# A change to a kernel

A Trainium2 kernel in raw Bass for eight cores. Each change is traced through the code before it is run; then its result is given, and at the end why.

## The inputs

From the reference program:

~~~python
kernel_name = 'mk_seq_postln_d4_jaxref_r8_7d17a3'
~~~

The reference program's inputs, by name, type and shape, before any split over the cores:

~~~text
L0_attn_x: float32 [16, 256, 128]
L0_attn_Wq: float32 [128, 128]
L0_attn_bq: float32 [128]
L0_attn_Wdown: float32 [128, 32]
L0_attn_bdown: float32 [32]
L0_attn_Wup: float32 [32, 256]
L0_attn_bup: float32 [256]
L0_attn_Wout: float32 [128, 128]
L0_attn_bout: float32 [128]
L0_ffn_wg1: float32 [128, 32]
L0_ffn_bg1: float32 [32]
L0_ffn_wg2: float32 [32, 8]
L0_ffn_w_in: float32 [8, 128, 256]
L0_ffn_w_out: float32 [8, 256, 128]
L1_attn_w_down_q: float32 [64, 128]
L1_attn_w_down_kv: float32 [64, 128]
L1_attn_w_up_q: float32 [1024, 64]
L1_attn_w_up_k: float32 [1024, 64]
L1_attn_w_up_v: float32 [1024, 64]
L1_attn_w_out: float32 [128, 1024]
L1_attn_ln_scale: float32 [128]
L1_attn_ln_bias: float32 [128]
L1_ffn_g_shared: float32 [128]
L1_ffn_W1_s: float32 [2, 128, 512]
L1_ffn_b1_s: float32 [2, 512]
L1_ffn_W2_s: float32 [2, 512, 128]
L1_ffn_b2_s: float32 [2, 128]
L1_ffn_g_routed: float32 [128]
L1_ffn_W1_r: float32 [8, 128, 512]
L1_ffn_b1_r: float32 [8, 512]
L1_ffn_W2_r: float32 [8, 512, 128]
L1_ffn_b2_r: float32 [8, 128]
L1_ffn_centroids: float32 [128, 8]
L2_attn_in_proj_w: float32 [512, 128]
L2_attn_conv_w: float32 [256, 4]
L2_attn_conv_b: float32 [256]
L2_attn_x_proj_w: float32 [40, 256]
L2_attn_dt_proj_w: float32 [256, 8]
L2_attn_dt_proj_b: float32 [256]
L2_attn_A_log: float32 [256, 16]
L2_attn_D: float32 [256]
L2_attn_out_proj_w: float32 [128, 256]
L2_ffn_shared_w1: float32 [512, 128]
L2_ffn_shared_w2: float32 [128, 512]
L2_ffn_experts_w1: float32 [8, 512, 128]
L2_ffn_experts_w2: float32 [8, 128, 512]
L2_ffn_gate_w: float32 [8, 128]
L3_attn_Wq: float32 [128, 128]
L3_attn_bq: float32 [128]
L3_attn_Wk: float32 [128, 128]
L3_attn_bk: float32 [128]
L3_attn_Wv: float32 [128, 128]
L3_attn_bv: float32 [128]
L3_attn_Wo: float32 [128, 128]
L3_attn_bo: float32 [128]
L3_ffn_w_gate: float32 [352, 128]
L3_ffn_w_up: float32 [352, 128]
L3_ffn_w_down: float32 [128, 352]
~~~

## The kernel

This version passes the check below. Parts that the changes do not touch are left out, as marked.

~~~python
from collections import namedtuple
from contextlib import ExitStack
import concourse.bass as bass
from concourse import mybir
F32, F32R, BF16, I32 = mybir.dt.float32, mybir.dt.float32r, mybir.dt.bfloat16, mybir.dt.int32
ALU = mybir.AluOpType
ACT = mybir.ActivationFunctionType
AX = mybir.AxisListType
P = 128
NCORES = 8
SEQS, T, D = 16, 256, 128
S = SEQS // NCORES
# ... lines 13 to 21 left out
class Room(ExitStack):
# ... lines 23 to 25 left out
    def __call__(self, name, shape, dt=F32):
        return self.enter_context(self.nc.sbuf_tensor(f"{self.tag}_{name}", shape, dt, side=self.side))
class Chain:
    def __init__(self, eng, sem):
        self.eng, self.sem, self.k = eng, sem, 0
# ... lines 31 to 38 left out
class Tail:
    def __init__(self, prog, room, s, out_ps, turn_ps, gain=1, next_eps=None, next_x=None):
        self.nc, self.prog, self.s, self.out_ps, self.turn_ps, self.gain = prog.nc, prog, s, out_ps, turn_ps, gain
        self.x = prog.X[:, s * KC:(s + 1) * KC, :]
        self.cols = slice(s * T, (s + 1) * T)
        def sem(name):
            return prog.semaphore(f"{room.tag}_{name}{s}")
# ... lines 46 to 56 left out
    def dve_stats(self, dve, link):
# ... lines 58 to 60 left out
        if self.next_eps is not None:
            ins = self.nc.vector.tensor_scalar(self.ve[:, KC:], self.mv[:, :, 1], 1.0 + self.next_eps, self.next_eps * LN_EPS,
                                               ALU.mult, ALU.add)
# ... lines 64 to 91 left out
class Fp4:
# ... lines 93 to 106 left out
    def dve_scale(self, link, src, N):
        v, B = self.nc.vector, N // self.BL
        link(v.tensor_reduce(self.am[:, 0:B], self.blocks(src), AX.X, ALU.max, apply_absolute_value=True))
# ... lines 110 to 112 left out
    def dve_scaled(self, link, src, N):
        link(self.nc.vector.tensor_tensor(self.blocks(self.v[:, 0:N]), self.blocks(src), self.wide(self.rsc, N), ALU.mult))
# ... lines 115 to 119 left out
    def dve_code(self, link, N):
        v, far, r = self.nc.vector, self.far[:, 0:N], self.r[:, 0:N]
        link(v.tensor_tensor(r, self.v[:, 0:N], far, ALU.add))
        link(v.tensor_tensor(r, r, far, ALU.subtract))
    def dve_rounded(self, out, lo, hi):
        b = slice(lo // self.BL, hi // self.BL)
        return self.nc.vector.tensor_tensor(self.blocks(out), self.blocks(self.r[:, lo:hi]),
                                            self.sc[:, b].unsqueeze(2).broadcast_to([P, b.stop - b.start, self.BL]), ALU.mult)
class Program:
# ... lines 129 to 131 left out
    def build(self):
        nc = self.nc
        with ExitStack() as c:
# ... lines 135 to 166 left out
            f2_setup, f2 = self.mixture(f2_room, "logits", ACT.Silu, 1, 4, high_by="vector")
# ... lines 168 to 182 left out
    def run(self, main, *setups, over=None):
        nc = self.nc
        def ahead(engine):
            def programs(eng, parts=slice(None)):
# ... lines 187 to 189 left out
        with nc.Block() as block:
            @block.sync
            def _(sp):
                main.sync(sp, ahead("sync"))
            @block.gpsimd
            def _(pool):
# ... lines 196 to 199 left out
            def _(act):
                main.scalar(act, ahead("scalar"))
            @block.tensor
            def _(pe):
                main.tensor(pe, ahead("tensor"))
            @block.vector
            def _(dve):
                main.vector(dve, ahead("vector"))
    def keep_running(self, bank, n):
        for _ in range(n):
# ... lines 210 to 214 left out
    def norm_stats(self, link, y, st, mv, ve, n, eps):
# ... lines 216 to 225 left out
        return v.tensor_scalar(ve, mv[:, :, 1], eps, None, ALU.add)
    def load_x(self, first):
        nc, I = self.nc, self.ins
# ... lines 229 to 232 left out
        def sync(sp):
            sp.dma_start(xt_in, I["xt"]).then_inc(xt_loaded, 16)
            first.sync(sp)
            sp.dma_start(self.idF[:], I["ident"]).then_inc(self.ident_loaded, 16)
            sp.dma_start(self.id2[:], I["ident2"]).then_inc(self.x_loaded, 16)
            sp.wait_ge(self.x_low, 1)
            sp.dma_start(self.X[:], I["x"].rearrange("(n p) d -> p n d", p=P)).then_inc(self.x_loaded, 16)
# ... lines 240 to 254 left out
    def head_attention(self, sb):
        nc, I, ps = self.nc, self.ins, self.ps
        H, DH, DL = 16, 8, 32
        SCALE = 1.0 / float(DH) ** 0.5
        def sem(name):
            return self.semaphore("a0_" + name)
# ... lines 261 to 272 left out
        def setup_sync(sp):
            sp.dma_start(up_in[:], I["a0_up"]).then_inc(up_loaded, 16)
            sp.dma_start(vec[:], I["a0_vec"]).then_inc(vec_loaded, 16)
            sp.dma_start(cs[:], I["a0_cs"]).then_inc(cs_loaded, 16)
            for dst, src in ((wout, "a0_wout"), (bout, "a0_bout"), (one_row, "one_row")):
                sp.dma_start(dst[:], I[src]).then_inc(loaded, 16)
        LOADED = 16 * 3
        def setup_scalar(act, part):
            if part == 0:
                act.dma_start(w_in[:], I["a0_w"]).then_inc(w_loaded, 16)
# ... lines 283 to 295 left out
        def main(load):
# ... lines 297 to 330 left out
            def gpsimd(pool, ahead):
                load.gpsimd(pool)
                for s in range(S):
                    for k in range(2):
                        pool.wait_ge(products[s], k + 1)
                        pool.tensor_tensor(qkv[s][:, k, :], rope_t[s][:, 2 * k, :], rope_t[s][:, 2 * k + 1, :],
                                           ALU.add).then_inc(qk_done[s], 1)
# ... lines 338 to 346 left out
            def scalar(act, ahead):
                load.scalar(act)
                act.wait_ge(vec_loaded, 16)
                for s in range(S):
                    act.wait_ge(lat_ps[s], 1)
                    act.activation(lat_h[s][:], bB[s][0:DL, 0:T], ACT.Identity, bias=vec[0:DL, 2:3]).then_inc(lat_half[s], 1)
# ... lines 353 to 360 left out
                for s in range(S):
                    act.wait_ge(v_ps[s], 1)
                    act.activation(qkv[s][:, 2, :], bB[s][:, T:2 * T], ACT.Identity, bias=vec[:, 5:6]).then_inc(v_done[s], 1)
                ahead(act, slice(0, 1))
                for n in SHIFTED:
                    act.wait_ge(shifted, at(SHIFTED, n))
                    act.activation(pe_[:, n, :, :], s_[:, n, :, :], ACT.Exp, scale=SCALE).then_inc(exp_done, 1)
                    if n == SHIFTED[-2]:
                        ahead(act, slice(1, None))
# ... lines 370 to 374 left out
            def tensor(pe, ahead):
# ... lines 376 to 396 left out
                def raised(s, r, out):
                    cols = slice(r * D, (r + 1) * D)
# ... lines 399 to 476 left out
            def vector(dve, ahead):
# ... lines 478 to 482 left out
                for s in range(S):
                    dve.wait_ge(lat_half[s], 1)
                    v.scalar_tensor_tensor(lat_l[s][:], bB[s][0:DL, 0:T], vec[0:DL, 2:3], lat_h[s][:].bitcast(F32),
                                           ALU.add, ALU.subtract).then_inc(lat_split[s], 1)
                def rope(s, k):
                    bank = (bA, bC)[k]
                    dve.wait_ge((q_ps, k_ps)[k][s], 1)
                    v.scalar_tensor_tensor(rope_t[s][:, 2 * k, :], bank[s][:, 0:T], vec[:, 3 * k:3 * k + 1], cos,
                                           ALU.add, ALU.mult)
                    v.scalar_tensor_tensor(rope_t[s][:, 2 * k + 1, :], bank[s][:, T:2 * T], vec[:, 3 * k + 1:3 * k + 2],
                                           sin, ALU.add, ALU.mult).then_inc(products[s], 1)
# ... lines 494 to 508 left out
                def shift(n):
# ... lines 510 to 513 left out
                    src = score[n].rearrange("p (h g) -> p h g", h=H)
                    if n not in SUMMED_BY_PE:
                        link(v.tensor_reduce(src, prod[:, n, :].rearrange("p (h g d) -> p h g d", h=H, g=H), AX.X, ALU.add))
                    link(v.tensor_reduce(mx[:, n, :], src, AX.X, ALU.max))
                    v.tensor_tensor(s_[:, n, :, :], src, mx[:, n, :].unsqueeze(2).broadcast_to([P, H, H]),
                                    ALU.subtract).then_inc(shifted, 1)
                def pv_products(n):
                    dve.wait_ge(exp_done, at(SHIFTED, n))
                    v.tensor_reduce(den[:, n, :], pe_[:, n, :, :], AX.X, ALU.add).then_inc(dchain, 1)
# ... lines 523 to 529 left out
                    else:
# ... lines 531 to 533 left out
                        v.tensor_reduce(out_view(n), prod[:, n, :].rearrange("p (h d g) -> p h d g", h=H, d=DH), AX.X,
                                        ALU.add).then_inc(dchain, 1)
# ... lines 536 to 538 left out
                def normalise(n):
                    src = out_view(n)
                    if n in BLENT_BY_PE:
                        dve.wait_ge(o_ps, at(BLENT_BY_PE, n))
                        src = tok[n][:, 2 * D:3 * D].rearrange("p (h d) -> p h d", h=H)
                        link(v.tensor_reduce(src, tok[n][:, 0:2 * D].rearrange("p (u h d) -> p h d u", u=2, h=H), AX.X, ALU.add))
                    v.tensor_tensor(on[:, n, :, :], src, rec[:, n, :].unsqueeze(2).broadcast_to([P, H, DH]),
# ... lines 546 to 574 left out
    def mixture(self, sb, router, act_fn, n_shared, ht, rms=False, biases=False, latent=False,
                high_by="scalar"):
        nc, I, ps, tag = self.nc, self.ins, self.ps, sb.tag
        NR = 8
        NE = n_shared + NR
        H = ht * P
        NU = NE * ht
        NB = NTOK
        HP, HR = 4, 4
        small = H <= 2 * P
        RAW, WR = (4, 6) if small else (3, 3)
        EARLY = 4 if small else 2
        GB = 3 if small else 2
        LAG = 3
        GT = {"mlp": 5, "sigmoid": 5, "logits": 4}[router]
        GK = 32
        R = 32 if router == "mlp" else NR
        bH, bO, bG, bR = (0, 1, 2, 6), (3, 4), 5, 7
        bV = bG if router == "mlp" else bR
        def sem(name):
            return self.semaphore(f"{tag}_{name}")
        wr_in, wrh, wrl = sb("wr_in", [P, R]), sb("wrh", [P, R], F32R), sb("wrl", [P, R], F32R)
        rank = sb("rank", [P, NR])
        sel = sb("sel", [2 * GK, NR * P], F32R)
        G = sb("G", [P, NTILE, 2, GK])
        w_in = sb("w_in", [P, RAW, 2 * H])
        w_h, w_l = sb("w_h", [P, WR, 2 * H], F32R), sb("w_l", [P, WR, 2 * H], F32R)
        loads = [(wr_in, "wr"), (rank, "rank")]
        if router == "mlp":
            wg2, bg1 = sb("wg2", [32, NR]), sb("bg1", [32, 1])
            loads += [(wg2, "wg2"), (bg1, "bg1")]
        if biases:
            b1, b2 = sb("b1", [P, NE * ht]), sb("b2", [2 * GK, P])
            b2h, b2l = sb("b2h", [2 * GK, P], F32R), sb("b2l", [2 * GK, P], F32R)
            loads += [(b1, "b1"), (b2, "b2")]
        if rms:
            gains = sb("gains", [P, 2])
            loads += [(gains, "gains")]
        first_loaded = [sem(f"first_expert_loaded{k}") for k in range(RAW)]
# ... lines 614 to 623 stand in the diff
                act.wait_ge(first_loaded[e], 16)
                act.activation(w_h[:, e, :], w_in[:, e, :], ACT.Copy).then_inc(first_high, 1)
            act.wait_ge(wr_loaded, 16 * len(loads))
            if biases:
                act.activation(b2h[:], b2[:], ACT.Copy)
            act.activation(wrh[:], wr_in[:], ACT.Copy).then_inc(wr_high, 1)
        def setup_vector(dve):
            for e in range(EARLY):
                dve.wait_ge(first_loaded[e], 16)
                nc.vector.tensor_copy(w_h[:, e, :], w_in[:, e, :]).then_inc(first_high, 1)
            dve.wait_ge(wr_loaded, 16 * len(loads))
            nc.vector.tensor_copy(wrh[:], wr_in[:]).then_inc(wr_high, 1)
        def setup_gpsimd(pool):
            pool.dma_start(sel[:], I[f"{tag}_sel"]).then_inc(sel_loaded, 16)
            for e in range(EARLY):
                pool.wait_ge(first_high, e + 1)
                pool.tensor_tensor(w_l[:, e, :], w_in[:, e, :], w_h[:, e, :].bitcast(F32), ALU.subtract)
            pool.memset(G[:], 0.0).then_inc(g_set, 1)
            if n_shared:
                pool.wait_ge(g_set, 1)
                pool.memset(G[:, :, 0, 0:n_shared], 1.0)
            pool.wait_ge(wr_high, 1)
            pool.tensor_tensor(wrl[:], wr_in[:], wrh[:].bitcast(F32), ALU.subtract)
            if biases:
                pool.tensor_tensor(b2l[:], b2[:], b2h[:].bitcast(F32), ALU.subtract)
            pool.wait_ge(sel_loaded, 16)
        setup = Engines(setup_sync, setup_gpsimd, *((idle, idle, setup_vector) if high_by == "vector" else
                                                    (setup_scalar, idle, idle)))
        def main():
            V, ta, te, tb_, s1, s2 = (sb(n, [P, NTILE, NR]) for n in ("V", "ta", "te", "tb", "s1", "s2"))
            m1, m2 = sb("m1", [P, NTILE]), sb("m2", [P, NTILE])
# ... lines 655 to 670 left out
            w_loaded = [sem(f"expert_loaded{k}") for k in range(RAW)]
# ... lines 672 to 677 left out
            if rms:
                rh_done, rl_done = sem("rms_high"), sem("rms_low")
# ... lines 680 to 689 left out
            def pieces(k):
                return slice(k // 3, k // 3 + 1) if k and k % 3 == 0 else slice(0)
# ... lines 692 to 696 left out
            def sync(sp, ahead):
                ahead(sp, slice(1, None))
                for e in range(RAW, NE):
                    if e - RAW >= EARLY:
                        sp.wait_ge(w_low, e - RAW - EARLY + 1)
                    sp.dma_start(w_in[:, e % RAW, :], I[f"{tag}_w"][e * P:(e + 1) * P, :]).then_inc(w_loaded[e % RAW], 16)
                ahead(sp, slice(1))
            def gpsimd(pool, ahead):
                def low(e):
                    pool.wait_ge(w_high, e - EARLY + 1)
                    pool.tensor_tensor(w_l[:, e % WR, :], w_in[:, e % RAW, :], w_h[:, e % WR, :].bitcast(F32),
                                       ALU.subtract).then_inc(w_low, 1)
                for e in range(NE):
# ... lines 710 to 712 left out
                    if acc_count(r) > 1 and 0 <= r < NR - 1:
                        pool.wait_ge(o_read, r + 1)
                        pool.wait_ge(acc_done, acc_count(r) - 1)
                        pool.tensor_tensor(acc[:], acc[:], tmp[:, r % 2, :], ALU.add).then_inc(acc_done, 1)
                    for k in range(e * ht, (e + 1) * ht):
                        ahead(pool, pieces(k))
                ahead(pool, slice(1))
                for s in range(S):
                    tail[s].pool(pool)
            def scalar(act, ahead):
                def split(e):
                    if e >= RAW:
                        act.wait_ge(w_loaded[e % RAW], 16 * (e // RAW))
                    if e >= WR:
                        act.wait_ge(o_ps, (e - WR + 1) * ht)
                    act.activation(w_h[:, e % WR, :], w_in[:, e % RAW, :], ACT.Copy).then_inc(w_high, 1)
                if router == "mlp":
                    act.wait_ge(hid_ps, 1)
                    act.activation(hid_r[:], ps[bR][0:32, :], ACT.Gelu, bias=bg1[:, 0:1]).then_inc(hid_kept, 1)
# ... lines 732 to 734 left out
                def rms_high(g):
                    if g:
                        act.wait_ge(rl_done, g)
# ... lines 738 to 742 left out
                for k in range(NU):
# ... lines 744 to 746 left out
                    act.activation(hidden, hidden, act_fn, bias=b1[:, k:k + 1] if biases else 0.0).then_inc(h_act, 1)
# ... lines 748 to 776 left out
                ahead(act, slice(1))
                for s in range(S):
                    if latent:
                        act.wait_ge(tail[s].xt_ps, 1)
                        act.activation(self.XH[:, s * T:(s + 1) * T], act_turn[s][:, 0:T], ACT.Identity, bias=self.latent_ln[:, 1:2],
# ... lines 782 to 784 left out
            def tensor(pe, ahead):
                def hidden(k):
# ... lines 787 to 794 left out
                    s = slice(j * P, (j + 1) * P)
# ... lines 796 to 799 left out
                    if rms and j == 0 and e in (0, n_shared):
                        pe.wait_ge(rl_done, 1 if e == 0 else 2)
                    nc.tensor.matmul(out, high, xl, start=False, stop=True).then_inc(h_ps, 1)
                def route():
# ... lines 804 to 808 left out
                    else:
                        for t in range(NTILE):
                            tile = slice(t * P, (t + 1) * P)
# ... lines 812 to 821 left out
                def gate(r):
# ... lines 823 to 826 left out
                    elif rms:
                        pe.wait_ge(rl_done, 2)
                    nc.tensor.matmul(ps[bG][:], sel[:, r * P:(r + 1) * P], gst[:], start=True, stop=True).then_inc(gbc_ps, 1)
                def outward(k):
# ... lines 831 to 843 left out
                    s = slice(H + j * P, H + (j + 1) * P)
# ... lines 845 to 854 left out
                for k in range(NU + LAG):
# ... lines 856 to 872 left out
                    if k == NU - 1:
                        ahead(pe, slice(1))
                def turn_out(s, src, stop):
                    for t in range(KC):
                        cols = slice(s * T + t * P, s * T + (t + 1) * P)
                        m = nc.tensor.matmul(tail[s].out_ps[:, t * P:(t + 1) * P], src[:, cols], self.idF[:], start=False,
# ... lines 879 to 898 left out
            def vector(dve, ahead):
# ... lines 900 to 929 left out
                def choose_second():
# ... lines 931 to 933 left out
                    link(v.scalar_tensor_tensor(ta[:].rearrange("p t r -> p (t r)"), s1[:].rearrange("p t r -> p (t r)"), -3e38,
                                                vals[:].rearrange("p t r -> p (t r)"), ALU.mult, ALU.add))
                    choose(ta, s2)
                    link(v.tensor_tensor(s1[:], s1[:], s2[:], ALU.add))
                def set_gates():
                    link(v.tensor_tensor(ta[:], te[:], s1[:], ALU.mult))
                    link(v.tensor_reduce(m1[:], (ta if router == "logits" else te)[:], AX.X, ALU.add))
# ... lines 941 to 949 left out
                def gated(r):
# ... lines 951 to 955 left out
                    src = ps[bO[(r + (n_shared > 0)) % 2]]
                    if r == NR - 1:
                        for s in range(S):
                            cols = slice(s * T, (s + 1) * T)
                            v.tensor_tensor(out[:, cols], src[:, cols], gsb[:, r % GB, cols], ALU.mult).then_inc(last_gated, 1)
                        return
                    v.tensor_tensor(out, src[:], gsb[:, r % GB, :], ALU.mult).then_inc(o_read, 1)
# ... lines 963 to 969 left out
                def rms_low(g):
                    dve.wait_ge(rh_done, g + 1)
                    v.scalar_tensor_tensor(RL[:, g, :], ps[bG][:], gains[:, g:g + 1], RH[:, g, :].bitcast(F32),
                                           ALU.mult, ALU.subtract).then_inc(rl_done, 1)
# ... lines 974 to 1009 left out
                ahead(dve, slice(1))
                for s in range(S):
                    tail[s].dve_stats(dve, link)
                def latent_in(s):
                    dve.wait_ge(tail[s].xt_ps, 1)
                    link(v.tensor_scalar(hf[s][:], dve_turn[s][:, 0:T], self.latent_ln[:, 0:1], self.latent_ln[:, 1:2],
                                         ALU.mult, ALU.add))
# ... lines 1017 to 1033 left out
    def latent_attention(self, sb):
        nc, I, ps = self.nc, self.ins, self.ps
        H, DH = 16, 64
# ... lines 1037 to 1044 left out
        LOW, HIGH = slice(0, P // 2), slice(P // 2, P)
# ... lines 1046 to 1050 left out
        def sem(name):
            return self.semaphore("a1_" + name)
# ... lines 1053 to 1062 left out
        def setup_sync(sp):
            for n in range(NUP):
                sp.dma_start(up_in[:, n, :], I["a1_up"][:, n * WU:(n + 1) * WU]).then_inc(up_loaded[n], 16)
            for dst, src in ((wd_in, "a1_wd"), (wout, "a1_wout"), (ln, "a1_ln"), (cs, "a1_cs"), (sel_in, "a1_sel")):
                sp.dma_start(dst[:], I[src]).then_inc(loaded, 16)
# ... lines 1068 to 1087 left out
        def main():
# ... lines 1089 to 1132 left out
            def third(k):
                return slice(k * WIDE, (k + 1) * WIDE)
# ... lines 1135 to 1140 left out
            def sync(sp, ahead):
                sp.dma_start(fw_in[:], I["f3_w"]).then_inc(fw_loaded, 16)
                ahead(sp)
                sp.wait_ge(fw_loaded, 16)
            def gpsimd(pool, ahead):
                for c in range(STEPS):
                    for r in range(2) if c < NG else ():
# ... lines 1148 to 1153 left out
                        pool.tensor_tensor(qk[:, m % RT, :], rt[:, m % RT, 0:T], rt[:, m % RT, T:2 * T], ALU.add).then_inc(add_done, 1)
# ... lines 1155 to 1220 left out
            def tensor(pe, ahead):
                issued = {"values": 0, "turns": 0}
                for i in range(S):
                    cols = slice(i * T, (i + 1) * T)
                    for r in range(2):
                        w = slice(r * P, (r + 1) * P)
                        m = mm3(nc, ps[bLAT[i]][:, r * T:(r + 1) * T], wdh[:, w], wdl[:, w], hh[:, cols], hl[:, cols])
                    m.then_inc(c_ps, 1)
                def project(g, r):
# ... lines 1230 to 1234 left out
                    cols, col = slice(i * T, (i + 1) * T), slice(j * P, (j + 1) * P)
# ... lines 1236 to 1240 left out
                def values(i, k, half):
# ... lines 1242 to 1250 left out
                    t, col = slice(i * T + k * P, i * T + (k + 1) * P), slice(half * 512, (half + 1) * 512)
# ... lines 1252 to 1271 left out
                def scores(g):
# ... lines 1273 to 1281 left out
                    for k in range(KC):
                        kt, cols = slice(k * P, (k + 1) * P), slice(k * T, (k + 1) * T)
# ... lines 1284 to 1381 left out
            def vector(dve, ahead):
                v = nc.vector
                link = Chain(dve, chain)
                for i in range(S):
                    cols = slice(i * T, (i + 1) * T)
# ... lines 1387 to 1440 left out
                    if 0 <= x < NG:
                        maximum(x, 0)
                    if 1 <= c <= NG:
                        q_low(c - 1)
                    if 0 <= x < NG:
                        maximum(x, 1)
                    for n, y in enumerate(weighed_at(c)):
                        if y < 3 * PIECES:
                            quantise(y)
                        normalise(y)
                        if projected_early(c + 1):
                            product(c + 1, n)
                    if c == STATS0:
                        tail[0].dve_stats(dve, link)
                    if c == NORM0:
                        tail[0].dve_next_norm(dve)
                        tail[0].dve_norm(dve)
                    if c == LOW0:
                        tail[0].dve_low(dve)
                    if c == NG + 1:
                        ahead(dve)
                tail[1].dve_stats(dve, link)
                tail[1].dve_norm(dve)
                tail[1].dve_next_norm(dve)
                tail[1].dve_low(dve)
            return Engines(sync, gpsimd, scalar, tensor, vector)
        return setup, main
    def selective_scan(self, sb):
        nc, I, ps = self.nc, self.ins, self.ps
        NST, KCONV, NCH = 16, 4, 2
# ... lines 1471 to 1477 stand in the diff
        xp_w, dt_w, out_w = sb("xp_w", [P, NCH, P]), sb("dt_w", [P, NCH * P]), sb("out_w", [P, NCH, D])
        sel = sb("sel", [64, 2 * NST * P], F32R)
        cw, cvec, a_log, am = sb("cw", [P, NCH, KCONV]), sb("cvec", [P, NCH, 3]), sb("a_log", [P, NCH, NST]), sb("a", [P, NCH, NST])
        w_loaded, loaded, sel_loaded, w_high = (sem("weights_loaded"), sem("constants_loaded"), sem("selectors_loaded"),
                                                sem("weights_high"))
        loads = ((xp_w, "m2_xp"), (dt_w, "m2_dt"), (out_w, "m2_out"), (cw, "m2_cw"), (cvec, "m2_cvec"), (a_log, "m2_alog"))
        def setup_sync(sp):
            sp.dma_start(w_in[:], I["m2_w"]).then_inc(w_loaded, 16)
            for dst, src in loads:
                sp.dma_start(dst[:], I[src]).then_inc(loaded, 16)
        def setup_scalar(act):
            act.wait_ge(w_loaded, 16)
            act.activation(wh[:], w_in[:], ACT.Copy).then_inc(w_high, 1)
        def selectors_gpsimd(pool):
            pool.dma_start(sel[:], I["m2_sel"]).then_inc(sel_loaded, 16)
        def setup_gpsimd(pool):
            pool.wait_ge(w_high, 1)
            pool.tensor_tensor(wl[:], w_in[:], wh[:].bitcast(F32), ALU.subtract)
            pool.wait_ge(loaded, 16 * len(loads))
            pool.wait_ge(sel_loaded, 16)
        setup = (Engines(setup_sync, setup_gpsimd, setup_scalar, idle, idle),
                 Engines(idle, selectors_gpsimd, idle, idle, idle))
        def main():
            sz, xt, delta, dx, cv = (sb(n, [P, NCH, NB]) for n in ("sz", "xt", "delta", "dx", "cv"))
            bc, bc_hi, dbl = sb("bc", [64, NB], F32R), sb("bc_hi", [64, NB], F32R), sb("dbl", [P, NB])
            ab, en, rl, one, lw = (sb(n, [P, NCH, NB]) for n in ("abs", "en", "relu", "one", "log"))
            dbu, h, hc, cs = (sb(n, [P, k, NB]) for n, k in (("dbu", RD), ("h", RH), ("hc", RC), ("cs", 2)))
            y, diag, loads_exp = sb("gated", [P, NCH, NB]), sb("diag", [P, NCH, P]), sb("loads_exp", [P, 1])
            bX, bZ, bDBL, bDP, bB, bC, bY = (4, 7), (5, 6), 0, (4, 7), (0, 1), (2, 3), (5, 6)
            tail = [Tail(self, sb, s, ps[bank][:, 0:T], ps[bank][:, T:2 * T]) for s, bank in zip(range(S), (7, 4))]
            dA = [ps[bank][:] for bank in bDP]
            def after_first(t):
                return t.rearrange("p (s t) -> p s t", s=S)[:, :, 1:]
            xz_ps, sz_done, conv_done, xt_done = sem("xz_ready"), sem("z_silu"), sem("conv_done"), sem("x_silu")
            dbl_ps, dt_kept, bc_kept, bc_low, dp_ps = (sem("bcdt_ready"), sem("dt_kept"), sem("bc_high"), sem("bc_low"),
                                                       sem("dt_ready"))
            ab_done, en_done, rl_done, lw_done, dx_done = (sem("abs_done"), sem("exp_done"), sem("relu_done"), sem("ln_done"),
                                                           sem("delta_ready"))
            b_ps, c_ps, c_kept = sem("b_broadcast"), sem("c_broadcast"), sem("c_kept")
            dA_done, dbu_done, h_done, hc_done, sum_done = (sem("decay_ready"), sem("input_ready"), sem("state_ready"),
                                                           sem("readout_ready"), sem("readout_summed"))
# ... lines 1519 to 1528 stand in the diff
                    pool.wait_ge(h_done, q + 1)
                    pool.wait_ge(c_kept, n + 1)
                    if q >= RC:
                        pool.wait_ge(sum_done, q - RC + 1)
                    pool.tensor_tensor(hc[:, q % RC, :], h[:, q % RH, :], cs[:, n % 2, :], ALU.mult).then_inc(hc_done, 1)
                for s in range(S):
                    tail[s].pool(pool)
            def scalar(act, ahead):
                act.wait_ge(xz_ps, NCH)
                act.activation(cv[:, 1, :], ps[bX[1]][:], ACT.Copy, scale=cw[:, 1, KCONV - 1:KCONV]).then_inc(first_tap, 1)
                for k in range(NCH):
                    act.wait_ge(xz_ps, NCH + k + 1)
                    act.activation(sz[:, k, :], ps[bZ[k]][:], ACT.Silu).then_inc(sz_done, 1)
                for k in range(NCH):
                    act.activation(diag[:, k, :], self.idF[:], ACT.Copy, scale=cvec[:, k, 2:3]).then_inc(diag_done, 1)
                for k in range(NCH):
                    act.wait_ge(conv_done, k + 1)
                    act.activation(xt[:, k, :], cv[:, k, :], ACT.Silu, bias=cvec[:, k, 0:1]).then_inc(xt_done, 1)
                act.activation(am[:], a_log[:], ACT.Exp).then_inc(a_exp, 1)
                act.wait_ge(dbl_ps, 1)
                act.activation(dbl[DT, :], ps[bDBL][DT, :], ACT.Copy).then_inc(dt_kept, 1)
                act.activation(bc[0:32, :], ps[bDBL][0:32, :], ACT.Copy)
                act.activation(bc_hi[32:64, :], ps[bDBL][32:64, :], ACT.Copy).then_inc(bc_kept, 1)
# ... lines 1552 to 1559 stand in the diff
                    act.wait_ge(en_done, k + 1)
                    act.activation(lw[:, k, :], en[:, k, :], ACT.Ln, bias=1.0).then_inc(lw_done, 1)
                act.activation(loads_exp[:], cvec[:, 0, 0:1], ACT.Exp)
                act.wait_ge(a_neg, 1)
                for q in range(NQ):
                    n, k = divmod(q, NCH)
                    if q < NCH:
                        act.wait_ge(dx_done, k + 1)
                    if q >= RA:
                        act.wait_ge(h_done, q - RA + 1)
                    act.activation(after_first(dA[q % RA]), after_first(delta[:, k, :]), ACT.Exp,
                                   scale=am[:, k, n:n + 1]).then_inc(dA_done, 1)
                    if k == 0:
                        act.wait_ge(c_ps, n + 1)
                        if n >= 2:
                            act.wait_ge(hc_done, 2 * n - 2)
                        act.activation(cs[:, n % 2, :], ps[bC[n % 2]][:], ACT.Copy).then_inc(c_kept, 1)
                for s in range(S):
                    tail[s].act(act)
            def tensor(pe, ahead):
                for bank, k in ((bX[0], 0), (bX[1], 1), (bZ[0], 2), (bZ[1], 3)):
                    s = slice(k * P, (k + 1) * P)
                    mm3(nc, ps[bank][:], wh[:, s], wl[:, s], self.XH[:], self.XL[:]).then_inc(xz_ps, 1)
                ahead(pe)
                for k in range(NCH):
                    self.keep_running(ps[bC[1]], 12)
                    pe.wait_ge(xt_done, k + 1)
# ... lines 1587 to 1595 stand in the diff
                    if n >= 2:
                        pe.wait_ge(dbu_done, 2 * n - 2)
                    elif n == 1:
                        pe.wait_ge(bc_kept, 1)
                    nc.tensor.matmul(ps[bB[n % 2]][:], sel[:, n * P:(n + 1) * P], bc[:], start=True, stop=True).then_inc(b_ps, 1)
                    if n >= 2:
                        pe.wait_ge(c_kept, n - 1)
                    nc.tensor.matmul(ps[bC[n % 2]][:], sel[:, (NST + n) * P:(NST + n + 1) * P], bc[:], start=True,
                                     stop=True).then_inc(c_ps, 1)
                broadcast(0)
                broadcast(1)
                pe.wait_ge(sz_done, NCH)
                pe.wait_ge(diag_done, NCH)
                for k in range(NCH):
                    nc.tensor.matmul(ps[bY[k]][:], diag[:, k, :], xt[:, k, :], start=True, stop=False)
                for q in range(NQ):
                    n, k = divmod(q, NCH)
                    if k == 0 and n + 2 < NST:
                        broadcast(n + 2)
                    if q < NQ - 1:
                        pe.wait_ge(hc_done, q + 1)
                    else:
                        pe.wait_ge(last_read, 1)
                    nc.tensor.matmul(ps[bY[k]][:], self.idF[:], hc[:, q % RC, :], start=False,
                                     stop=(n == NST - 1)).then_inc(sum_done, 1)
                for s in range(S):
                    tail[s].pe_residual()
                for k in range(NCH):
                    for s in range(S):
                        pe.wait_ge(y_done, k * S + s + 1)
                        for t in range(KC):
                            m = nc.tensor.matmul(tail[s].out_ps[:, t * P:(t + 1) * P],
                                                 y[:, k, s * T + t * P:s * T + (t + 1) * P], out_w[:, k, :],
                                                 start=False, stop=(t == KC - 1 and k == NCH - 1))
                        if k == NCH - 1:
                            m.then_inc(tail[s].y_ps, 1)
                self.keep_running(ps[bB[0]], 12)
                for s in range(S):
                    tail[s].pe(pe)
                self.keep_running(ps[bB[0]], 8)
            def vector(dve, ahead):
                v = nc.vector
                link = Chain(dve, chain)
                for k in range(NCH):
                    dve.wait_ge(xz_ps, k + 1)
                    src, dst = (t.rearrange("p (s t) -> p s t", s=S) for t in (ps[bX[k]][:], cv[:, k, :]))
                    if k == 0:
                        link(v.tensor_scalar(dst, src, cw[:, k, KCONV - 1:KCONV], None, ALU.mult))
                    else:
                        dve.wait_ge(first_tap, 1)
                    for back in range(1, KCONV):
                        w = cw[:, k, KCONV - 1 - back:KCONV - back]
                        m = v.scalar_tensor_tensor(dst[:, :, back:], src[:, :, 0:T - back], w, dst[:, :, back:], ALU.mult, ALU.add)
                        if back < KCONV - 1:
                            link(m)
                    m.then_inc(conv_done, 1)
                ahead(dve)
                dve.wait_ge(bc_kept, 1)
# ... lines 1654 to 1675 stand in the diff
                def inputs(q):
                    n, k = divmod(q, NCH)
                    if q < NCH:
                        dve.wait_ge(dx_done, k + 1)
                    dve.wait_ge(b_ps, n + 1)
# ... lines 1681 to 1695 stand in the diff
                v.tensor_tensor(hc[:, (NQ - 1) % RC, :], h[:, (NQ - 1) % RH, :], cs[:, (NST - 1) % 2, :],
                                ALU.mult).then_inc(last_read, 1)
                for k in range(NCH):
                    dve.wait_ge(sum_done, NQ - NCH + k + 1)
                    for s in range(S):
                        cols = slice(s * T, (s + 1) * T)
                        v.tensor_tensor(y[:, k, cols], ps[bY[k]][:, cols], sz[:, k, cols], ALU.mult).then_inc(y_done, 1)
                for s in range(S):
                    tail[s].dve_stats(dve, link)
                for s in range(S):
                    tail[s].dve_norm(dve)
                for s in range(S):
                    tail[s].dve_low(dve)
            return Engines(sync, gpsimd, scalar, tensor, vector)
        return setup, main
    def window_attention(self, sb):
        nc, I, ps = self.nc, self.ins, self.ps
        W, H = 3, 16
        DH = D // H
        SCALE = 1.0 / 8.0 ** 0.5
        PAST = -1e30
        def sem(name):
            return self.semaphore("a3_" + name)
        def both(make, name, *a):
            return [make(f"{name}{s}", *a) for s in range(S)]
        w_in = sb("w_in", [P, 3 * D])
        wh, wl = sb("wh", [P, 3 * D], F32R), sb("wl", [P, 3 * D], F32R)
        wo, bo, one_row = sb("wo", [P, D]), sb("bo", [1, KC * D]), sb("one_row", [1, P])
        vec, heads = sb("vec", [P, 3]), sb("heads", [P, P])
        kp, vp = both(sb, "kp", [P, W - 1 + T]), both(sb, "vp", [P, W - 1 + T])
        w_loaded, loaded, w_high = sem("weights_loaded"), sem("constants_loaded"), sem("weights_high")
        def setup_sync(sp):
            sp.dma_start(w_in[:], I["a3_w"]).then_inc(w_loaded, 16)
            rest = ((wo, "a3_wo"), (bo, "a3_bo"), (vec, "a3_vec"), (heads, "a3_heads"), (one_row, "one_row"))
            for dst, src in rest:
                sp.dma_start(dst[:], I[src]).then_inc(loaded, 16)
# ... lines 1732 to 1742 left out
        def main():
# ... lines 1744 to 1772 left out
            def scalar(act, ahead):
                for s in range(S):
                    act.wait_ge(qk_ps[s], 1)
                    act.activation(q[s][:], bA[s][:, 0:T], ACT.Identity, bias=vec[:, 0:1])
                    act.activation(kp[s][:, W - 1:], bA[s][:, T:2 * T], ACT.Identity, bias=vec[:, 1:2]).then_inc(qk_kept[s], 1)
                for s in range(S):
                    act.wait_ge(v_ps[s], 1)
                    act.activation(vp[s][:, W - 1:], bB[s][:, 0:T], ACT.Identity, bias=vec[:, 2:3]).then_inc(v_kept[s], 1)
# ... lines 1781 to 1823 left out
            def vector(dve, ahead):
# ... lines 1825 to 1839 left out
                for s in range(S):
                    dve.wait_ge(exp_done[s], 1)
                    v.tensor_reduce(den[s][:], e[s][:].rearrange("p j t -> p t j"), AX.X, ALU.add).then_inc(den_done[s], 1)
# ... lines 1843 to 1850 left out
                for s in range(S):
                    dve.wait_ge(pv0_done[s], 1)
                    dve.wait_ge(pv_done[s], 1)
                    v.tensor_reduce(o[s][:], pv[s][:].rearrange("p j t -> p t j"), AX.X, ALU.add).then_inc(o_done[s], 1)
# ... lines 1855 to 1865 left out
    def fp4_mlp(self, sb):
        nc, I, ps = self.nc, self.ins, self.ps
        NCH = WIDE // P
# ... lines 1869 to 1871 left out
        def sem(name):
            return self.semaphore("f3_" + name)
# ... lines 1874 to 1876 left out
        def turn_weights():
            turned, kept = sem("weightsT_ready"), sem("weightsT_kept")
            banks = ps[7], ps[3], ps[7]
            def scalar(act):
                for k, (dst, bank) in enumerate(zip((wg[:], wu[:], wd[:].rearrange("p c d -> p (c d)")), banks)):
                    act.wait_ge(turned, k + 1)
                    act.activation(dst, bank[:, 0:NIP], ACT.Copy).then_inc(kept, 1)
# ... lines 1884 to 1893 left out
        def main():
# ... lines 1895 to 1971 left out
            def vector(dve, ahead):
                v = nc.vector
                link = Chain(dve, chain)
                def code(s, src, N, between=idle):
                    fp4[s].dve_scale(link, src, N)
                    fp4[s].dve_scaled(link, src, N)
# ... lines 1978 to 2008 left out
def layout_weights(inp):
# ... lines 2010 to 2016 left out
    H, DH, DL = 16, 8, 32
# ... lines 2018 to 2047 left out
    a["f1_wr"], a["f2_wr"] = f["L1_ffn_centroids"], f["L2_ffn_gate_w"].T
    a["f1_w"] = experts(cat([f["L1_ffn_W1_s"], f["L1_ffn_W1_r"]]), cat([f["L1_ffn_W2_s"], f["L1_ffn_W2_r"]]))
    a["f1_b1"] = cat([f["L1_ffn_b1_s"], f["L1_ffn_b1_r"]]).reshape(-1, P).T
    b2 = np.zeros((2, 32, P), np.float32)
    b2[:, 0:10] = cat([f["L1_ffn_b2_s"], f["L1_ffn_b2_r"]])
    a["f1_b2"] = b2.reshape(64, P)
    a["f1_gains"] = np.stack([f["L1_ffn_g_shared"], f["L1_ffn_g_routed"]], 1)
    a["f2_w"] = experts(cat([f["L2_ffn_shared_w1"][None], f["L2_ffn_experts_w1"]]).transpose(0, 2, 1),
                        cat([f["L2_ffn_shared_w2"][None], f["L2_ffn_experts_w2"]]).transpose(0, 2, 1))
    swap = np.arange(1024).reshape(-1, 2)[:, ::-1].reshape(-1)
    uq, uk, uv = (f[f"L1_attn_w_up_{n}"] for n in "qkv")
    wdq, wdkv = f["L1_attn_w_down_q"], f["L1_attn_w_down_kv"]
    a["a1_wd"] = cat([wdq, wdq, wdkv, wdkv]).T
    a["a1_up"] = cat([cat([uq.T, uq[swap].T, uk.T, uk[swap].T, uv.T], 1)] * 2)
    a["a1_wout"] = f["L1_attn_w_out"].T.reshape(8, P, D).transpose(1, 0, 2)
    a["a1_ln"] = np.stack([f["L1_attn_ln_scale"], f["L1_attn_ln_bias"]], 1)
    inv = 1.0 / 10000.0 ** (np.arange(0, 64, 2, dtype=np.float32) / 64)
    freqs = np.outer(np.arange(T, dtype=np.float32), inv)
    pair = np.arange(P) % 64 // 2
    tabs = [cat([g_(freqs), g_(freqs)], -1)[:, ::2][:, pair].T.astype(np.float32) for g_ in (np.cos, np.sin)]
    tabs[1] = tabs[1] * np.where(np.arange(P) % 2 == 0, -1, 1).astype(np.float32)[:, None]
    a["a1_cs"] = cat(tabs, 1)
    sel = np.zeros((P, 2, P), np.float32)
    for n in range(4):
        sel[P // 2 * (n % 2) + n, n // 2] = 1
    a["a1_sel"] = sel.reshape(P, 2 * P)
    a["m2_w"] = f["L2_attn_in_proj_w"].T
    xpw = f["L2_attn_x_proj_w"].T.reshape(2, P, 40)
    xp = np.zeros((P, 2, P), np.float32)
    for k in range(2):
        xp[:, k, 0:32] = xp[:, k, 32:64] = xpw[k][:, 8:40]
# ... lines 2079 to 2084 stand in the diff
    halves = lambda w: w.reshape(2, P, -1).transpose(1, 0, 2)
    a["m2_xp"], a["m2_dt"], a["m2_sel"] = xp, dtw, sel.reshape(64, -1)
    a["m2_out"], a["m2_cw"], a["m2_alog"] = halves(f["L2_attn_out_proj_w"].T), halves(f["L2_attn_conv_w"]), halves(f["L2_attn_A_log"])
    a["m2_cvec"] = halves(np.stack([f["L2_attn_conv_b"], f["L2_attn_dt_proj_b"], f["L2_attn_D"]], 1))
    def rows(w):
        w = cat([w, np.zeros((384 - w.shape[0], D), np.float32)])
        return w.reshape(3, P, D).transpose(1, 0, 2).reshape(P, -1)
    wd = cat([f["L3_ffn_w_down"], np.zeros((D, 384 - 352), np.float32)], 1)
    a["f3_w"] = cat([rows(f["L3_ffn_w_gate"]), rows(f["L3_ffn_w_up"]), wd], 1)
    a["a3_w"] = cat([f["L3_attn_Wq"].T, f["L3_attn_Wk"].T, f["L3_attn_Wv"].T], 1)
    a["a3_wo"], a["a3_bo"] = f["L3_attn_Wo"].T, np.tile(f["L3_attn_bo"], KC)[None]
    a["a3_vec"] = np.stack([f["L3_attn_bq"], f["L3_attn_bk"], f["L3_attn_bv"]], 1)
    a["a3_heads"] = np.kron(np.eye(16, dtype=np.float32), np.ones((8, 8), np.float32))
    return {"in_" + k: np.ascontiguousarray(v) for k, v in a.items()}
def kernel(**inputs):
    import numpy as np
    import concourse.bacc as bacc
    from concourse.bass_utils import run_bass_kernel_spmd as run
    weights = layout_weights(inputs)
    x = np.asarray(inputs["L0_attn_x"]).reshape(NCORES, NTOK, D)
    arrays = [dict(weights, in_x=np.ascontiguousarray(x[c]), in_xt=np.ascontiguousarray(x[c].T)) for c in range(NCORES)]
    nc = bacc.Bacc("TRN2", target_bir_lowering=False, num_devices=NCORES)
    ins = {k[3:]: nc.dram_tensor(k, v.shape, mybir.dt.from_np(v.dtype), kind="ExternalInput").ap()
           for k, v in arrays[0].items()}
    out = nc.dram_tensor("out_0", (NTOK, D), F32, kind="ExternalOutput").ap()
    Program(nc, ins, out).build()
    r = run(nc, arrays, core_ids=list(range(NCORES)))
    return np.concatenate([r.results[c]["out_0"] for c in range(NCORES)]).reshape(SEQS, T, D)
~~~

## The check

Each version is built for the chip and then run in the instruction-level simulator with its race detector on. The run must end, and the outputs must be finite and agree with the reference within bounds. A version can fail by a data race, a semaphore race, a deadlock, NaN or inf, wrong values, a read of memory that it has not written, or a refusal by the build. The simulator fills memory that was never written with NaN and refuses most reads of bytes that still belong to an earlier tile. The race detector takes semaphore waits and drains, with what follows from them, as order. Queue order serves between TensorE's matmuls and transposes, except in the row-tile case below; on another engine it does not order a compute instruction's write after an earlier compute instruction's read, whatever the distance. It also counts as data races, when nothing orders them, two engines on one PSUM bank and 32-partition quadrant, reads included; two matmuls from different row tiles of one tiling mode into one bank and quadrant; and two Pool instructions in which different Q7 cores both read or both write the same 16 partitions, the cores being counted from each operand's start partition. A wait on an engine's compute instruction covers its earlier compute instructions. Most reads of SBUF or PSUM bytes last written under another tensor's name are refused, padding included.

## Change 1, to the kernel above

~~~diff
--- before.py
+++ after.py
@@ -614,10 +614,12 @@
         wr_loaded, sel_loaded, wr_high, first_high, g_set = (sem("router_loaded"), sem("selectors_loaded"), sem("router_high"),
                                                              sem("first_experts_high"), sem("gates_preset"))
         def setup_sync(sp):
+            small_loads_behind = 0 if high_by == "vector" else RAW - 1
             for e in range(RAW):
                 sp.dma_start(w_in[:, e, :], I[f"{tag}_w"][e * P:(e + 1) * P, :]).then_inc(first_loaded[e], 16)
-            for dst, src in loads:
-                sp.dma_start(dst[:], I[f"{tag}_{src}"]).then_inc(wr_loaded, 16)
+                if e == small_loads_behind:
+                    for dst, src in loads:
+                        sp.dma_start(dst[:], I[f"{tag}_{src}"]).then_inc(wr_loaded, 16)
             sp.wait_ge(first_loaded[RAW - 1], 16)
         def setup_scalar(act):
             for e in range(EARLY):
@@ -1471,7 +1473,7 @@
         NB = NTOK
         NQ = NST * NCH
         RA, RD, RH, RC = 2, 3, 4, 3
-        DT = slice(64, 96)
+        DT, BIASED = slice(64, 96), slice(64, 97)
         def sem(name):
             return self.semaphore("m2_" + name)
         w_in, wh, wl = sb("w_in", [P, 4 * P]), sb("wh", [P, 4 * P], F32R), sb("wl", [P, 4 * P], F32R)
@@ -1519,10 +1521,13 @@
             one_done, sp_step, delta_done = sem("one_plus_exp"), sem("softplus_step"), sem("softplus_done")
             first_tap = sem("first_tap")
             diag_done, last_read = sem("diagonal_ready"), sem("last_readout")
+            ones_set = sem("ones_for_bias")
             y_done, chain, a_exp, a_neg = sem("gated_ready"), sem("dve_chain"), sem("a_exp"), sem("a_negated")
             def sync(sp, ahead):
                 ahead(sp)
             def gpsimd(pool, ahead):
+                pool.memset(dbl[96:97, :], 1.0).then_inc(ones_set, 1)
+                pool.wait_ge(ones_set, 1)
                 ahead(pool)
                 for q in range(NQ - 1):
                     n = q // NCH
@@ -1552,8 +1557,7 @@
                 ahead(act)
                 for k in range(NCH):
                     act.wait_ge(dp_ps, k + 1)
-                    act.activation(ab[:, k, :], ps[bDP[k]][:], ACT.Abs, bias=cvec[:, k, 1:2]).then_inc(ab_done, 1)
-                for k in range(NCH):
+                    act.activation(ab[:, k, :], ps[bDP[k]][:], ACT.Abs).then_inc(ab_done, 1)
                     act.wait_ge(ab_done, k + 1)
                     act.activation(en[:, k, :], ab[:, k, :], ACT.Exp, scale=-1.0).then_inc(en_done, 1)
                 for k in range(NCH):
@@ -1587,9 +1591,10 @@
                     m = nc.tensor.matmul(ps[bDBL][:], xp_w[:, k, :], xt[:, k, :], start=(k == 0), stop=(k == NCH - 1))
                 m.then_inc(dbl_ps, 1)
                 self.keep_running(ps[bC[1]], 6)
+                pe.wait_ge(ones_set, 1)
                 pe.wait_ge(dt_kept, 1)
                 for k in range(NCH):
-                    nc.tensor.matmul(ps[bDP[k]][:], dt_w[DT, k * P:(k + 1) * P], dbl[DT, :], start=True,
+                    nc.tensor.matmul(ps[bDP[k]][:], dt_w[BIASED, k * P:(k + 1) * P], dbl[BIASED, :], start=True,
                                      stop=True).then_inc(dp_ps, 1)
                 pe.wait_ge(bc_low, 1)
                 def broadcast(n):
@@ -1654,22 +1659,20 @@
                 v.tensor_tensor(bc[32:64, :], ps[bDBL][32:64, :], bc_hi[32:64, :].bitcast(F32), ALU.subtract).then_inc(bc_low, 1)
                 dve.wait_ge(a_exp, 1)
                 v.tensor_scalar(am[:], am[:], -1.0, None, ALU.mult).then_inc(a_neg, 1)
-                for k in range(NCH):
-                    dve.wait_ge(ab_done, k + 1)
-                    v.tensor_scalar(rl[:, k, :], ps[bDP[k]][:], cvec[:, k, 1:2], 0.0, ALU.add, ALU.max).then_inc(rl_done, 1)
-                for k in range(NCH):
+                def correction(k):
                     dve.wait_ge(en_done, k + 1)
                     v.tensor_scalar(one[:, k, :], en[:, k, :], 1.0, 1.0, ALU.add, ALU.subtract).then_inc(one_done, 1)
                     dve.wait_ge(one_done, k + 1)
                     v.tensor_tensor(one[:, k, :], en[:, k, :], one[:, k, :], ALU.subtract).then_inc(sp_step, 1)
-                for k in range(NCH):
+                def positive_part(k):
+                    dve.wait_ge(dp_ps, k + 1)
+                    dve.wait_ge(sp_step, k + 1)
+                    v.scalar_tensor_tensor(rl[:, k, :], ps[bDP[k]][:], 0.0, one[:, k, :], ALU.max, ALU.add).then_inc(rl_done, 1)
+                def step_size(k):
+                    dve.wait_ge(lw_done, k + 1)
                     dve.wait_ge(rl_done, k + 1)
-                    dve.wait_ge(sp_step, k + 1)
+                    dve.wait_ge(ab_done, k + 1)
                     v.memset(dA[k][:, 0:NB:T], 0.0)
-                    v.tensor_tensor(rl[:, k, :], rl[:, k, :], one[:, k, :], ALU.add).then_inc(sp_step, 1)
-                for k in range(NCH):
-                    dve.wait_ge(lw_done, k + 1)
-                    dve.wait_ge(sp_step, NCH + k + 1)
                     v.tensor_tensor(delta[:, k, :], rl[:, k, :], lw[:, k, :], ALU.add).then_inc(delta_done, 1)
                     dve.wait_ge(delta_done, k + 1)
                     v.tensor_tensor(dx[:, k, :], delta[:, k, :], xt[:, k, :], ALU.mult).then_inc(dx_done, 1)
@@ -1681,15 +1684,23 @@
                     if q >= RD:
                         dve.wait_ge(h_done, q - RD + 1)
                     v.tensor_tensor(dbu[:, q % RD, :], dx[:, k, :], ps[bB[n % 2]][:], ALU.mult).then_inc(dbu_done, 1)
+                correction(0)
+                positive_part(0)
+                correction(1)
+                step_size(0)
                 inputs(0)
+                positive_part(1)
                 for q in range(NQ):
-                    if q + 1 < NQ:
+                    if 0 < q < NQ - 1:
                         inputs(q + 1)
                     dve.wait_ge(dbu_done, q + 1)
                     dve.wait_ge(dA_done, q + 1)
                     if q >= RH:
                         dve.wait_ge(hc_done, q - RH + 1)
                     v.tensor_tensor_scan(h[:, q % RH, :], dA[q % RA], dbu[:, q % RD, :], 0.0, ALU.mult, ALU.add).then_inc(h_done, 1)
+                    if q == 0:
+                        step_size(1)
+                        inputs(1)
                 dve.wait_ge(c_kept, NST)
                 dve.wait_ge(sum_done, NQ - RC)
                 dve.wait_ge(h_done, NQ)
@@ -2079,6 +2090,7 @@
         xp[:, k, 64:72] = xpw[k][:, 0:8]
     dtw = np.zeros((P, 256), np.float32)
     dtw[64:72] = f["L2_attn_dt_proj_w"].T
+    dtw[96] = f["L2_attn_dt_proj_b"]
     sel = np.zeros((64, 32, P), np.float32)
     for n in range(32):
         sel[n, n] = sel[32 + n, n] = 1
~~~

### Trace

1. Hunks in order.
 - `setup_sync` of `mixture`: the small loads (`wr_loaded`) move inside the expert loop, behind load `e == small_loads_behind`.
 - Scan: a new `BIASED = slice(64, 97)`.
 - A new semaphore `ones_set`; Pool presets `dbl[96:97, :]` to 1.0 and waits on it.
 - ACT: `Abs` loses its bias and is fused into one loop with `Exp`.
 - PE: a wait on `ones_set`; the matmul into `ps[bDP[k]]` now has K = 33.
 - DVE: the softplus loops become `correction`, `positive_part` and `step_size`, which touch `one`, `rl`, `dA` (banks 4 and 7), `delta`, `dx` and the semaphores `rl_done`, `sp_step`, `delta_done`.
 - DVE main loop: a staggered start.
 - Host: `dtw[96]` holds the bias.

2. Are the router loads all still issued, once? With `high_by="scalar"` the index is RAW-1, so the order is as before. For f2, "vector" gives index 0: expert 0, then every small load, then experts 1 and 2 (RAW is 3 if H exceeds 256, else 4). `wr_loaded` still gets 16 per load, and the waits are for `16 * len(loads)`, the full total. Each expert has its own `first_loaded[e]`, so no partial count is shared. DVE waits for the first EARLY experts and SP for the last. Nothing here depends on issue order.

3. Pool's preset: `pool.memset(dbl[96:97, :], 1.0)` is the first Pool instruction of this main and waits for nothing. Can it strike bytes still used by the previous layer? The block boundary must decide. `setup_gpsimd` ends with `pool.tensor_tensor(wl[:], ...)` without any increment, yet this main's PE begins with `mm3(... wh[:, s], wl[:, s], self.XH[:], self.XL[:])` without a wait. The end of the `nc.Block()` in `run`, one block per main, can order those. The same boundary puts the memset after all earlier layers. The code of the boundary itself is not printed.

4. Does the memset conflict inside this main? ACT writes `dbl[DT, :]`, partitions 64 to 95; Pool writes partition 96. They are disjoint. The next Pool work is behind `pool.wait_ge(ones_set, 1)`, so the Trainium skill's warning in its GPSIMD page, that consecutive Pool instructions do not order the Q7 cores, is met with a semaphore wait. The memset is in SBUF, which Pool can write.

5. The K = 33 matmul: `dt_w[BIASED, ...]` and `dbl[BIASED, :]` both start at partition 64. Rows 64 to 96 need more than one 32-row strip, and a 64-row tile at position 64 holds them. The output has 128 partitions and 512 fp32 columns, one bank. Who writes the 33 rows? `dbl` 64-95 by ACT (`dt_kept` 1), 96 by Pool (`ones_set` 1), both waited on by PE. `dt_w` is loaded whole from `m2_dt`, an array of 128 by 256, and Pool waits for `16 * len(loads)` in the setup.

6. Values of the bias: `dtw[96] = f["L2_attn_dt_proj_b"]`, 256 entries, sliced by `k * P`. `cvec` came from `halves`, which maps channel k*128+p to row p, chunk k. The matmul's output partition p for chunk k is column k*128+p. They agree. Rows 72 to 95 of `dtw` are zero. Thus PSUM holds x + b, so the bias is not lost from `Abs` and not added twice in `positive_part`. All operands are fp32.

7. Row tiles: this matmul is a 64-row tile at row 64. The selector matmuls use 64 rows at row 0 (`sel[:, ...]`, `bc[:]`), in the same tiling mode. Do they share a bank? Selectors write `bB` (0, 1) and `bC` (2, 3); this one writes 4 and 7. No shared bank. The earlier writers of 4 and 7 here are the K = 128 projections, whose results were read before `xt_done`.

8. ACT loop. k=0: `dp_ps` 1, Abs on bank 4, `ab_done` 1, wait 1, Exp, `en_done` 1. k=1: `dp_ps` 2, bank 7, `ab_done` 2, `en_done` 2. PE can write bank 7 while ACT reads bank 4, which is a different bank. Then the Ln loop waits for `en_done` 1 and 2. No wait here is on DVE, so DVE's new order cannot block it.

9. DVE prologue, with counts.
 - `correction(0)`: `en_done` 1, `one_done` 1, wait 1, `sp_step` 1.
 - `positive_part(0)`: `dp_ps` 1, `sp_step` 1, reads bank 4 and `one`. ACT's Abs on bank 4 is finished because `en_done` 1 follows it. `rl_done` 1.
 - `correction(1)`: `en_done` 2, `sp_step` 2.
 - `step_size(0)`: `lw_done` 1, `rl_done` 1, `ab_done` 1; the memset into bank 4 is behind both readers. `delta_done` 1, `dx_done` 1.
 - `inputs(0)`: reads bank 0, `dbu_done` 1.
 - `positive_part(1)`: bank 7, after the Abs covered by `en_done` 2; `rl_done` 2.
 The operand mix is one PSUM input, one SBUF input and an immediate, which is within the one-PSUM-input rule. Its value is max(x, 0) + correction, as before.

10. ACT at q=0 now may start after `dx_done` 1, while DVE is in `inputs(0)` or `positive_part(1)`. It writes bank 4; DVE reads banks 0 and 7. No shared bank. The memset columns precede `dx_done` 1, so the wait covers them. At q=1 ACT waits for `dx_done` 2, after DVE's last use of bank 7 in `step_size(1)`.

11. Main loop. q=0: no `inputs`; waits `dbu_done` 1, `dA_done` 1; scan, `h_done` 1; then `step_size(1)` (`lw_done` 2, `rl_done` 2, `ab_done` 2) gives `dx_done` 2, and `inputs(1)` gives `dbu_done` 2. q=1: `inputs(2)`, which needs `b_ps` 2. q=2: `inputs(3)` needs `h_done` 1. q=30: `inputs(31)`. q=31: none. All 32 inputs are made once, in order.

12. A cycle? PE's `broadcast(2)` waits for `dbu_done` 2 and `c_kept` 1, before its q=0 readout. `dbu_done` 2 now needs `h_done` 1, which needs `dA_done` 1, which needs only `dx_done` 1. `c_kept` 1 needs `c_ps` 1 from `broadcast(0)`. None of these needs PE past `broadcast(1)`, so PE proceeds. Bank 0 is rewritten only after `inputs(0)` and `inputs(1)` have read it.

13. Removed waits: the old `sp_step` count of NCH + k + 1 is gone with its second increment, and every remaining `sp_step` wait is at most 2, the total produced. `rl` now has one writer per chunk.

14. Weighing: no fault was found. The riskiest access is the unguarded memset of `dbl[96:97, :]`, closed within the main by `pe.wait_ge(ones_set, 1)` and, against earlier layers, by the block boundary. One semaphore more is used, and the allocator is not printed. The forecast is a pass.

Verdict before the run: it passes the check (chance of passing: 87 in 100).

### Result

The version passed the check. It also gave the right result on a Trainium2 chip.

## Why change 1 passed

A near version failed with a data race:

~~~text
RaceCondition: Serialization hazard (Pool instruction with Q7 core 0 writing SBUF partitions 96-111 then Pool instruction with Q7 core 6 writing SBUF partitions 96-111): the earlier instruction is Pool instruction #118 and engine Pool is only synchronized with Pool instructions through #117 when the current instruction issues; two Q7 cores both reading, or both writing, the same 16 SBUF partitions at the same time can corrupt data and hang the Pool engine (seen on trn2 hardware). Make the Pool engine wait for the earlier instruction's completion before it issues the current one.
Earlier instruction:
[cut]
~~~

From that version to this one:

~~~diff
--- before.py
+++ after.py
@@ -1528,4 +1528,5 @@
             def gpsimd(pool, ahead):
                 pool.memset(dbl[96:97, :], 1.0).then_inc(ones_set, 1)
+                pool.wait_ge(ones_set, 1)
                 ahead(pool)
                 for q in range(NQ - 1):
~~~

The riskiest place is the new Pool instruction `pool.memset(dbl[96:97, :], 1.0)`. Its operand starts at partition 96 and Q7 cores are counted from the start partition, so core 0 serves partitions 96-111. A later Pool instruction whose operand starts at partition 0, such as the subtract into `w_l` over all 128 partitions in a mixture's `setup_gpsimd`, serves 96-111 with core 6. The Trainium skill's GPSIMD page says that consecutive Pool instructions are no barrier between Q7 cores: a core starts the next instruction when its own share is done. Program order on Pool therefore does not hold core 6 back behind core 0.

The line that does is `pool.wait_ge(ones_set, 1)`, placed after the memset's `then_inc(ones_set, 1)` and before `ahead(pool)`. The near version lacked only that line, and the message names core 0 writing 96-111, then core 6 writing 96-111, with Pool not synchronized through the earlier instruction. Its instruction text is cut, but the only line added is a Pool wait for the memset and the fault goes with it, so the earlier one is the memset. Which later instruction was the second is not printed, since the body of `ahead` is left out.

PE's own `pe.wait_ge(ones_set, 1)` is not enough. It orders the matmul and whatever waits in turn for its results, the `hc` multiply behind `h_done` included, but it does not hold back the Pool work that `ahead(pool)` issues before that. The deciding rule comes from the message and the check's text, with the GPSIMD page behind it.

The trace in hindsight. The forecast was right. Step 4 decided it: it quoted the wait on `ones_set` and the rule that Pool instructions do not order the Q7 cores. It did not count that core 0, not core 6, serves partition 96 for the memset.

Step 3 is false where it says "`setup_gpsimd` ends with `pool.tensor_tensor(wl[:], ...)`": that function ends with `pool.wait_ge(loaded, 16 * len(loads))` and `pool.wait_ge(sel_loaded, 16)`.

Step 14 is wrong to call the memset unguarded and to say that `pe.wait_ge(ones_set, 1)` closes it within the main: that wait guards the matmul's read, while the race with later Pool work is closed by the Pool wait that step 4 quoted.

Step 3 also rested on the unprinted block boundary, and step 5 on an inferred 64-row tile for 33 rows. The pass settles the 33-row matmul, the memset against earlier layers and the semaphore count as far as the check goes; the correct chip run supports the values.

To carry over. When a change adds a Pool instruction whose operand starts above partition 0, recount its Q7 cores from that start and look for a Pool wait on its completion before the next Pool instruction that touches the same 16 partitions with another core. A wait on the consuming engine does not replace it, unless that later Pool instruction itself waits for something that follows from it.
